# Transformer block: self-attention, cross-attention, top-2 expert feed-forward, layer norms

A Trainium2 kernel in raw Bass, and a series of changes to it. Each change is traced through the code, then its result is given.

The kernel runs in phases, among them `project`, `attend`, `norm_route`, `experts` and `combine`, each with one instruction stream per engine and explicit semaphores. In `norm_route` a loop of `B` = 4 passes handles `TB` = 8 tiles of 128 tokens per pass, normalises them, adds cross-attention and scatters `pay` rows into per-expert regions of `xe_dram`. `experts` walks `FFN_TILES` = 72 tiles in groups of `U` = 4 with rotating buffers, and `combine` adds the weighted expert rows and normalises again. A `Line` gives an engine one semaphore: `emit` adds 1 per operation in a fixed order, and other engines wait for the count of a named operation. `Ticks` objects count DMA completions and other single steps in the same way.

## The inputs

The reference program's inputs, by name, type and shape:

~~~text
x: float32 [4, 1024, 256]
ctx_1024: float32 [4, 77, 256]
L0_attn_w_q: float32 [256, 256]
L0_attn_w_k: float32 [256, 256]
L0_attn_w_v: float32 [256, 256]
L0_attn_w_o: float32 [256, 256]
L0_xattn_Wq: float32 [256, 256]
L0_xattn_bq: float32 [256]
L0_xattn_Wk: float32 [256, 256]
L0_xattn_bk: float32 [256]
L0_xattn_Wv: float32 [256, 256]
L0_xattn_bv: float32 [256]
L0_ffn_gate_w: float32 [256, 8]
L0_ffn_gate_b: float32 [8]
L0_ffn_w1: float32 [8, 256, 1024]
L0_ffn_b1: float32 [8, 1024]
L0_ffn_w2: float32 [8, 1024, 256]
L0_ffn_b2: float32 [8, 256]
~~~

## The kernel

This version passes the check below. Parts that the changes do not touch are left out, as marked.

~~~python
from contextlib import ExitStack
import numpy as np
import concourse.bass as bass
from concourse import mybir
F32, BF16 = mybir.dt.float32, mybir.dt.bfloat16
I32, U32 = mybir.dt.int32, mybir.dt.uint32
ALU, ACT, AX = mybir.AluOpType, mybir.ActivationFunctionType, mybir.AxisListType
P = 128
B, S, D = 4, 1024, 256
C = 77
H, HD = 16, 16
NE, F = 8, 1024
KD = D // P
TB = S // P
NT = B * TB
FT = F // P
NH = B * H
EPS = 1e-5
Q_PARTS = "hhhmml"
K_PARTS = "hmlhmh"
STACK = 16 * len(Q_PARTS)
FULL = STACK + 3
ROWS_E = B * S + P
FFN_TILES = 2 * NT + NE
SPARE = FFN_TILES - 2 * NT
X_ROWS = NE * ROWS_E + SPARE * P
PAYLOAD = 260
Y_ROWS = 2 * B * S + (NE + SPARE) * P
class Ticks:
    def __init__(self, sem, per=0, by=1, credit=0):
        self.sem, self.per, self.by, self.credit = sem, per, by, credit
    def value(self, it, k):
        return it * (self.per * self.by) + (k + self.credit) * self.by
    def wait(self, eng, it, k):
        v = self.value(it, k)
        if isinstance(v, int) and v <= 0:
            return
        eng.wait_ge(self.sem, v)
def build_program(nc, x, xT, wqT, wkT, wvT, woT, ctxT, cWqT, cbq, cWk, cbk, cWv, cbv,
                  gate_w, gate_b, w1, b1T, w2, b2, eye, lower, steps, out):
    top = ExitStack()
    def tools(stack):
        return (lambda n, s, d: stack.enter_context(nc.sbuf_tensor(n, s, d)),
                lambda n, s, d=F32: stack.enter_context(nc.psum_tensor(n, s, d)),
                lambda n, **kw: Ticks(stack.enter_context(nc.semaphore(n)), **kw))
    q_dram = nc.dram_tensor("q_stacks", [NH, STACK, S], BF16).ap()
    k_dram = nc.dram_tensor("k_stacks", [NH, STACK, S], BF16).ap()
    xe_dram = nc.dram_tensor("x_by_expert", [X_ROWS, PAYLOAD], F32).ap()
    ye_dram = nc.dram_tensor("y_by_token", [Y_ROWS, D], F32).ap()
    x2_dram = nc.dram_tensor("x2", [B * S, D], F32).ap()
# ... lines 51 to 99 left out
    def wait(self, eng, it, name, ago=0):
        v = (it - ago) * self.per + self.index[name] + 1 + self.credit if isinstance(it, int) else \
            it * self.per + (self.index[name] + 1 + self.credit - ago * self.per)
        if isinstance(v, int) and v <= 0:
            return
        eng.wait_ge(self.sem, v)
    def begin(self, eng):
        if self.credit:
            eng.sem_inc(self.sem, self.credit)
    def emit(self, it, ops, skip=lambda name: False):
        for name in self.order:
            if not skip(name):
                ops[name[0]](it, *name[1:]).then_inc(self.sem, 1)
def settle(eng, sem):
    eng.sem_inc(sem, 1)
# ... lines 115 to 117 left out
def project(nc, env):
    g = Names(env)
    with ExitStack() as st:
        def sb(n, s, d=F32): return st.enter_context(nc.sbuf_tensor(n, s, d))
        def ps(n, s, d=F32): return st.enter_context(nc.psum_tensor(n, s, d))
        def sem(n, **kw): return Ticks(st.enter_context(nc.semaphore(n)), **kw)
        CH = 512
        NC = S // CH
        U = 2
# ... lines 127 to 144 left out
        NQ = 4 * NC
        NV = TB // 2
# ... lines 147 to 159 left out
            def _(sp):
                sp.dma_start(w_qk[:, 0], g.wqT.rearrange("(k p) n -> p k n", p=P)).then_inc(qk_in.sem, 16)
                sp.dma_start(w_qk[:, 1], g.wkT.rearrange("(k p) n -> p k n", p=P)).then_inc(qk_in.sem, 16)
                sp.dma_start(w_v[:, :, :], g.wvT.rearrange("(k p) n -> p k n", p=P)).then_inc(v_in.sem, 16)
                for i in range(4):
                    sp.sem_inc(stored[i].sem, stored[i].value(0, 0))
                with sp.Fori(0, B // U) as it:
                    for u in range(U):
                        for j in range(4):
                            which, m = divmod(j, KD)
                            l_done.wait(sp, it, u * NQ + NC * (j + 1))
                            order, dst = ((Q_PARTS, g.q_dram), (K_PARTS, g.k_dram))[which]
                            head = (it * U + u) * H + m * (H // KD)
                            for r, name in enumerate(order):
                                sp.dma_start(dst[bass.ds(head, H // KD), 16 * r:16 * r + 16, :],
                                             part[:, j, "hml".index(name), :]).then_inc(stored[j].sem, 16)
                for i in range(4):
                    stored[i].wait(sp, B // U - 1, U)
# ... lines 178 to 258 left out
            def _(pool):
                with pool.Fori(0, B // U) as it:
                    for u in range(U):
                        qk_done.wait(pool, it, (u + 1) * NQ - U * NQ)
                        v_done.wait(pool, it, (u + 1) * NV - U * NV)
                        for k in range(KD):
                            pool.dma_start(xs[:, u, k, :], g.xT[k * P:(k + 1) * P, bass.ds((it * U + u) * S, S)]
                                           ).then_inc(x_in[u].sem, 16)
# ... lines 267 to 315 left out
def attend(nc, env):
    g = Names(env)
    LEAD = 14
    U = 4
    UN = U * TB
    IT = NH // U
    HALF = S // 2
    SCALE = float(HD) ** -0.5
    VW = 32
    with ExitStack() as st:
        def sb(n, s, d=F32): return st.enter_context(nc.sbuf_tensor(n, s, d))
        def ps(n, s, d=F32): return st.enter_context(nc.psum_tensor(n, s, d))
        def sem(n, **kw): return Ticks(st.enter_context(nc.semaphore(n)), **kw)
# ... lines 329 to 347 left out
        POOL_OPS = 6
# ... lines 349 to 366 left out
        with nc.Block() as block:
            @block.sync
            def _(sp):
                sp.dma_start(g.w1_sb[:, :, :, :].rearrange("p e k f -> p (e k) f"),
                             g.w1.rearrange("e (k p) f -> p (e k) f", p=P)).then_inc(g.w1_in.sem, 16)
                def load(it, i):
                    b_done.wait(sp, it, 2 * TB * (i - U + 1))
                    head = it * U + i
                    sp.dma_start(qs[i % U][0:STACK, :], g.q_dram[bass.ds(head, 1)].rearrange("h r t -> (h r) t")
                                 ).then_inc(loaded[i % U].sem, 16)
                    sp.dma_start(ks[i % U][0:STACK, :], g.k_dram[bass.ds(head, 1)].rearrange("h r t -> (h r) t")
                                 ).then_inc(loaded[i % U].sem, 16)
                def rows(it, i):
                    parts_out.wait(sp, it, i + 1)
                    sp.dma_start(qs[i % U][STACK:FULL, :], neg_rows[i % 2][:, :]).then_inc(rows_in[i % U].sem, 16)
                for i in range(3):
                    load(0, i)
                rows(0, 0)
                def body(it):
                    for i in range(U):
                        if there(it, i + 3):
                            load(it, i + 3)
                        if there(it, i + 1):
                            rows(it, i + 1)
                over(sp, body)
            @block.gpsimd
            def _(pool):
                one = g.ones[:, :]
                set_up.wait(pool, 0, U + 3)
                g.made.wait(pool, 0, 4)
                def chain(it, i, j, op):
                    pool_step.wait(pool, it, POOL_OPS * i + j)
                    op().then_inc(pool_step.sem, 1)
                def values(it, i):
                    pv_done.wait(pool, it, TB * (i - 1))
                    chain(it, i, 0, lambda: pool.tensor_tensor(
                        vs[i % 2][:, :, 0:HD], g.v_all[:, bass.ds(it * U + i, 1)].rearrange("p h t d -> p (h t) d"),
                        one.rearrange("p (t d) -> p t d", t=TB), ALU.mult))
                def split(it, i):
                    max_done.wait(pool, it, TB * (i + 1))
                    parts_t.wait(pool, it, i - 1)
                    dst, src = neg_parts[i % 2], mx[i % 2][:, :]
                    chain(it, i, 1, lambda: pool.tensor_tensor(neg[:, :], src, minus[:, :], ALU.mult))
                    chain(it, i, 2, lambda: pool.tensor_tensor(dst[:, 0, :], neg[:, :], one[:, 0:TB], ALU.mult))
                    chain(it, i, 3, lambda: pool.tensor_tensor(left[:, :], neg[:, :], dst[:, 0, :], ALU.subtract))
                    chain(it, i, 4, lambda: pool.tensor_tensor(dst[:, 1, :], left[:, :], one[:, 0:TB], ALU.mult))
                    chain(it, i, 5, lambda: pool.tensor_tensor(dst[:, 2, :], left[:, :], dst[:, 1, :], ALU.subtract))
                values(0, 0)
                split(0, 0)
                def body(it):
                    for i in range(U):
                        if there(it, i + 1):
                            values(it, i + 1)
                            split(it, i + 1)
                over(pool, body)
            @block.tensor
            def _(pe):
# ... lines 424 to 467 left out
                g.made.wait(pe, 0, 4)
                set_up.wait(pe, 0, U + 2)
                for n in range(TB):
                    score_max(0, n)
# ... lines 472 to 518 left out
            def _(dve):
# ... lines 520 to 525 left out
                def normalise(it, i):
                    o_t.wait(dve, it, i + 1)
                    tile = po[i % 2][:, D:2 * D].rearrange("p (t j d) -> p t j d", t=2, j=4)
                    r = rec[i % 2][:, :].rearrange("p (j t) -> p t j", j=4)
                    dve.reciprocal(r, tile[:, :, :, HD]).then_inc(rec_done.sem, 1)
                    rec_done.wait(dve, it, i + 1)
                    dst = g.attn[:, bass.ds(it * U + i, 1)].rearrange("p h (j t) d -> p t (h j) d", j=4)
                    dve.tensor_tensor(dst, tile[:, :, :, 0:HD],
                                      r.rearrange("p t (j o) -> p t j o", o=1).to_broadcast([P, 2, 4, HD]),
                                      ALU.mult).then_inc(norm_done.sem, 1)
                for i in range(U):
                    dve.memset(ks[i][STACK:FULL, :], 1.0).then_inc(set_up.sem, 1)
                for i in range(2):
                    dve.memset(vs[i][:, :, HD:VW], 1.0).then_inc(set_up.sem, 1)
                dve.memset(minus[:, :], -1.0).then_inc(set_up.sem, 1)
                for n in range(LEAD):
                    maxima(0, n)
# ... lines 543 to 551 left out
def norm_route(nc, env):
    g = Names(env)
    G = TB // 2
    BETA = D ** -0.5
    with ExitStack() as st:
        def sb(n, s, d=F32): return st.enter_context(nc.sbuf_tensor(n, s, d))
        def ps(n, s, d=F32): return st.enter_context(nc.psum_tensor(n, s, d))
        def sem(n): return st.enter_context(nc.semaphore(n))
# ... lines 560 to 592 left out
        T = range(TB)
# ... lines 594 to 616 left out
        x_in, scattered, x2_out = sem("nr_x_in"), sem("scattered"), sem("x2_out")
        payload_free, payload_left = sem("payload_free"), sem("payload_left")
        set_up, table_step, pads_in, spare_in = (sem(n) for n in ("nr_set_up", "table_step", "pads_in", "spare_in"))
        SC = 16 * 2 * TB
        with nc.Block() as block:
            @block.sync
            def _(sp):
                sp.dma_start(g.w2_sb[:, :, :, :].rearrange("p e f d -> p (e f) d"),
                             g.w2.rearrange("e (f p) d -> p (e f) d", p=P)).then_inc(g.w2_in.sem, 16)
                sp.sem_inc(x2_out, 16)
                with sp.Fori(0, B) as it:
                    dve_l.wait(sp, it, ("mix", TB - 1), ago=1)
                    sp.dma_start(xt[:, :, :], g.x.rearrange("(b t p) d -> p b t d", p=P, t=TB)
                                 [:, bass.ds(it, 1)].rearrange("p b t d -> p (b t) d")).then_inc(x_in, 16)
                    dve_l.wait(sp, it, ("norm_2", TB - 1))
                    sp.dma_start(g.x2_dram.rearrange("(b t p) d -> p b t d", p=P, t=TB)
                                 [:, bass.ds(it, 1)].rearrange("p b t d -> p (b t) d"), pay[0][:, :, 0:D]).then_inc(x2_out, 16)
                sp.wait_ge(x2_out, 16 * B + 16)
                sp.wait_ge(table_step, 2)
                at_row = NE * ROWS_E
                sp.dma_start(g.xe_dram[at_row:at_row + SPARE * P, :].rearrange("(k p) d -> p k d", p=P),
                             pay[1][:, 0:SPARE, :]).then_inc(spare_in, 16)
                sp.wait_ge(spare_in, 16)
            @block.tensor
            def _(pe):
                def turn(src, i, t):
                    for k in range(KD):
                        mm = pe.transpose(pT[i][:, k, :], src[:, k * P:(k + 1) * P], g.ident[:, :])
                    return mm
                def turn_a(it, t):
                    act_l.wait(pe, it, ("gather", t))
                    if t >= 2:
                        act_l.wait(pe, it, ("copy_a", t - 2))
                    return turn(at[t % 2], t % 2, t)
                def product(out, src, rhs, last=None):
                    for k in range(KD):
                        mm = pe.matmul(out, src[:, k, :], rhs(k), start=k == 0, stop=last is None and k == KD - 1)
# ... lines 654 to 656 left out
                def proj(it, t):
                    act_l.wait(pe, it, ("copy_a", t))
                    if t >= 2:
                        dve_l.wait(pe, it, ("add", t - 2))
                    return product(pO[t % 2][:, :], turned[t % 2], lambda k: g.woT_sb[:, k, :])
                def turn_1(it, t):
                    dve_l.wait(pe, it, ("norm_1", t))
                    act_l.wait(pe, it, ("copy_1", t - 2) if t >= 2 else ("copy_a", TB - 2 + t))
                    return turn(xt[:, t], t % 2, t)
                def score(it, t):
                    act_l.wait(pe, it, ("copy_1", t))
                    if t >= 2:
                        act_l.wait(pe, it, ("soft", t - 2))
                    return product(pS[t % 2][:, :], turned[t % 2], lambda k: g.fold[:, k, bass.ds(it * C, C)],
                                   g.fold_b[:, bass.ds(it * C, C)])
                def turn_p(it, t):
                    act_l.wait(pe, it, ("soft", t))
                    if t:
                        act_l.wait(pe, it, ("copy_p", t - 1))
                    return pe.transpose(pPT[:, :], pr[t % 2][:, :], g.ident[:, :])
                def cross(it, t):
                    act_l.wait(pe, it, ("copy_p", t))
                    dve_l.wait(pe, it, ("mix", t - 2) if t >= 2 else ("add", TB - 2 + t))
                    return pe.matmul(pO[t % 2][:, :], prT[t % 2][:, :],
                                     g.cv[:, bass.ds(it, 1), :].rearrange("c b d -> c (b d)"), start=True, stop=True)
                def turn_2(it, t):
                    dve_l.wait(pe, it, ("norm_2", t))
                    act_l.wait(pe, it, ("copy_2", t - 2) if t >= 2 else ("copy_1", TB - 2 + t))
                    return turn(pay[0][:, t], t % 2, t)
                def gate(it, t):
                    act_l.wait(pe, it, ("copy_2", t))
                    if t == 0:
                        dve_l.wait(pe, it, ("pos",), ago=1)
                    return product(pG[:, 0, t, :], turned[t % 2], lambda k: g.gate_sb[:, k, :], g.gate_b_sb[:, :])
                def rank(it):
                    dve_l.wait(pe, it, ("both",))
                    return pe.matmul(pG[:, 1].rearrange("p t e -> p (t e)"), g.below[:, :],
                                     both[:, :, :].rearrange("p t e -> p (t e)"), start=True, stop=True)
# ... lines 695 to 701 left out
            def _(act):
                def gather(it, t):
                    pe_l.wait(act, it, ("turn_a", t - 2) if t >= 2 else ("turn_a", TB - 2 + t), ago=0 if t >= 2 else 1)
                    return act.copy(at[t % 2][:, :].rearrange("p (h d) -> p h d", h=H),
                                    g.attn[:, bass.ds(it * H, H), t, :])
                def take(t, user, ago=0):
                    return act.copy(turned[t % 2][:, :, :], pT[t % 2][:, :, :])
                def copy_a(it, t):
                    pe_l.wait(act, it, ("turn_a", t))
                    pe_l.wait(act, it, ("proj", t - 2) if t >= 2 else ("gate", TB - 2 + t), ago=0 if t >= 2 else 1)
                    return take(t, "proj")
                def copy_1(it, t):
                    pe_l.wait(act, it, ("turn_1", t))
                    pe_l.wait(act, it, ("score", t - 2) if t >= 2 else ("proj", TB - 2 + t))
                    return take(t, "score")
                def copy_2(it, t):
                    pe_l.wait(act, it, ("turn_2", t))
                    pe_l.wait(act, it, ("gate", t - 2) if t >= 2 else ("score", TB - 2 + t))
                    return take(t, "gate")
                def soft(it, t):
                    dve_l.wait(act, it, ("neg", t))
                    pe_l.wait(act, it, ("turn_p", t - 2) if t >= 2 else ("turn_p", TB - 2 + t), ago=0 if t >= 2 else 1)
                    return act.activation(pr[t % 2][:, :], pS[t % 2][:, :], ACT.Exp, scale=BETA,
                                          bias=cneg[:, t:t + 1], accum_out=csum[:, t:t + 1])
                def copy_p(it, t):
                    pe_l.wait(act, it, ("turn_p", t))
                    pe_l.wait(act, it, ("cross", t - 2) if t >= 2 else ("cross", TB - 2 + t), ago=0 if t >= 2 else 1)
                    return act.copy(prT[t % 2][:, :], pPT[:, :])
                def second(it, t):
                    dve_l.wait(act, it, ("norm_2", t))
                    if t == 0:
                        act.wait_ge(payload_free, it + 1)
                    return act.copy(pay[1][:, t, 0:D], pay[0][:, t, 0:D])
                def gap_exp(it):
                    dve_l.wait(act, it, ("gap",))
                    return act.activation(gap_e[:, :], gap[:, :], ACT.Exp)
                act_l.begin(act)
                with act.Fori(0, B) as it:
                    act_l.emit(it, locals())
            @block.vector
            def _(dve):
                def add(it, t):
                    pe_l.wait(dve, it, ("proj", t))
                    if t == 0:
                        dve.wait_ge(x_in, it * 16 + 16)
                    return dve.tensor_tensor(xt[:, t], pO[t % 2][:, :], xt[:, t], ALU.add)
                def stat(src, t):
                    return dve.bn_stats(stats[:, t, :], src)
                def stat_1(it, t):
                    dve_l.wait(dve, it, ("add", t))
                    return stat(xt[:, t], t)
                def aggr_1(it, t):
                    dve_l.wait(dve, it, ("stat_1", t))
                    if t == 0:
                        pool_l.wait(dve, it, ("rstd", 2, 1), ago=1)
                    settle(dve, g.settled)
                    return dve.bn_aggr(mv[:, t, :], stats[:, t, :])
                def normalise(it, n, t, dst, src):
                    pool_l.wait(dve, it, ("rstd", n, t // G))
                    return dve.tensor_scalar(dst, src, mv[:, t, 0:1], rstd[:, t:t + 1], ALU.subtract, ALU.mult)
                def norm_1(it, t):
                    return normalise(it, 1, t, xt[:, t], xt[:, t])
                def max(it, t):
                    pe_l.wait(dve, it, ("score", t))
                    if t < 2:
                        act_l.wait(dve, it, ("soft", TB - 2 + t), ago=1)
                    return dve.tensor_reduce(cmax[:, t:t + 1], pS[t % 2][:, :], AX.X, ALU.max)
                def neg(it, t):
                    dve_l.wait(dve, it, ("max", t))
                    return dve.tensor_scalar(cneg[:, t:t + 1], cmax[:, t:t + 1], -BETA, None, ALU.mult)
                def rec(it, t):
                    act_l.wait(dve, it, ("soft", t))
                    return dve.reciprocal(crec[:, t:t + 1], csum[:, t:t + 1])
                def mix(it, t):
                    dve_l.wait(dve, it, ("rec", t))
                    pe_l.wait(dve, it, ("cross", t))
                    if t == 0:
                        dve.wait_ge(payload_free, it + 1)
                        dve.wait_ge(x2_out, it * 16 + 16)
                    return dve.scalar_tensor_tensor(pay[0][:, t, 0:D], pO[t % 2][:, :], crec[:, t:t + 1], xt[:, t],
                                                    ALU.mult, ALU.add)
                def stat_2(it, t):
                    dve_l.wait(dve, it, ("mix", t))
                    return stat(pay[0][:, t, 0:D], t)
                def aggr_2(it, t):
                    dve_l.wait(dve, it, ("stat_2", t))
                    settle(dve, g.settled)
                    return dve.bn_aggr(mv[:, t, :], stats[:, t, :])
                def norm_2(it, t):
                    return normalise(it, 2, t, pay[0][:, t, 0:D], pay[0][:, t, 0:D])
                def row(it, i):
                    return dve.tensor_scalar(pay[i][:, :, D].bitcast(I32), g.step_c[:, bass.ds(it * TB + g.col["token"].start, TB)],
                                             float(i), None, ALU.add)
                def logits(it):
                    pe_l.wait(dve, it, ("gate", TB - 1))
                    return dve.tensor_copy(lg[:, :, :], pG[:, 0])
                def top_(it, t):
                    if t == 0:
                        dve_l.wait(dve, it, ("logits",))
                        settle(dve, g.settled)
                    return dve.max(top[:, t, :], lg[:, t, :])
                def top_i_(it, t):
                    dve_l.wait(dve, it, ("top", t))
                    settle(dve, g.settled)
                    return dve.max_index(top_i[:, t, :], top[:, t, :], lg[:, t, :])
                def top_f_(it):
                    dve_l.wait(dve, it, ("top_i", TB - 1))
                    return dve.tensor_copy(top_f[:, :, :], top_i[:, :, 0:2])
                def by_expert(ap):
# ... lines 811 to 813 left out
                def hot_(it, i):
                    dve_l.wait(dve, it, ("top_f",))
                    return dve.tensor_tensor(hot[i][:, :, :], by_expert(top_f[:, :, i]), by_tile(g.step_c[:, g.col["iota8"]]),
                                             ALU.is_equal)
                def both_(it):
                    dve_l.wait(dve, it, ("hot", 1))
                    return dve.tensor_tensor(both[:, :, :], hot[0][:, :, :], hot[1][:, :, :], ALU.add)
                def gap_(it):
                    act_l.wait(dve, it, ("gap_exp",), ago=1)
                    return dve.tensor_tensor(gap[:, :], top[:, :, 1], top[:, :, 0], ALU.subtract)
                def base_(it, t):
                    if t == 0:
                        dve_l.wait(dve, it, ("base", TB), ago=1)
                        return dve.tensor_copy(base[:, 0, :], g.run[:, :])
                    pe_l.wait(dve, it, ("total",))
                    dve_l.wait(dve, it, ("base", t - 1))
                    dst = g.run[:, :] if t == TB else base[:, t, :]
                    return dve.tensor_tensor(dst, base[:, t - 1, :], pG[:, 2, t - 1, :], ALU.add)
                def pos_(it):
                    dve_l.wait(dve, it, ("base", TB))
                    return dve.tensor_tensor(pos[:, :, :], pG[:, 1], base[:, 0:TB, :], ALU.add)
                def region(it):
                    dve_l.wait(dve, it, ("pos",))
                    return dve.tensor_tensor(pos[:, :, :], pos[:, :, :], by_tile(g.step_c[:, g.col["region"]]), ALU.add)
                def pick(it, i):
                    dve_l.wait(dve, it, ("sum", 0) if i else ("region",))
                    return dve.tensor_tensor(picked[:, :, :], pos[:, :, :], hot[i][:, :, :], ALU.mult)
                def sum_(it, i):
                    dve_l.wait(dve, it, ("pick", i))
                    return dve.tensor_reduce(pos_f[:, i, :], picked[:, :, :], AX.X, ALU.add)
                def pos_i_(it):
                    dve_l.wait(dve, it, ("sum", 1))
                    return dve.tensor_copy(pos_i[:, :, :], pos_f[:, :, :])
                def weights(i, it):
                    return g.c_sum[:, i, bass.ds(it * TB, TB)]
                def one_plus(it):
                    act_l.wait(dve, it, ("gap_exp",))
                    return dve.tensor_scalar(gap[:, :], gap_e[:, :], 1.0, None, ALU.add)
                def w_first(it):
                    dve_l.wait(dve, it, ("one_plus",))
                    return dve.reciprocal(weights(0, it), gap[:, :])
                def w_second(it):
                    dve_l.wait(dve, it, ("w_first",))
                    return dve.tensor_tensor(weights(1, it), gap_e[:, :], weights(0, it), ALU.mult)
                ops = dict(locals())
                ops.update({n[:-1]: f for n, f in list(ops.items()) if n.endswith("_") and callable(f)})
                dve_l.begin(dve)
                dve.memset(eps[:, :], EPS).then_inc(set_up, 1)
                for i in range(2):
                    dve.memset(pay[i][:, :, D:PAYLOAD], 0.0).then_inc(set_up, 1)
                dve.wait_ge(set_up, 3)
                with dve.Fori(0, B) as it:
                    dve_l.emit(it, ops)
                dve.wait_ge(payload_free, B + 1)
                dve.wait_ge(x2_out, 16 * B + 16)
                tile_table(dve, g, st, nc, pay, pos_i, xt, table_step)
            @block.gpsimd
            def _(pool):
# ... lines 872 to 877 left out
                pool_l.begin(pool)
                pool.wait_ge(set_up, 3)
                pool.sem_inc(payload_free, 1)
                with pool.Fori(0, B) as it:
                    pool_l.emit(it, {"var": var, "rstd": rstd_})
                    dve_l.wait(pool, it, ("pos_i",))
                    act_l.wait(pool, it, ("second", TB - 1))
                    settle(pool, payload_left)
                    for i in range(2):
                        for t in T:
                            pool.indirect_dma_start(g.xe_dram, bass.IndirectOffsetOnAxis(pos_i[:, i, t:t + 1], 0),
                                                    pay[i][:, t, :], None, bounds_check=X_ROWS - 1).then_inc(scattered, 16)
                    pool.wait_ge(scattered, it * SC + SC)
                    pool.sem_inc(payload_free, 1)
                pool.wait_ge(table_step, 2)
# ... lines 893 to 896 left out
def tile_table(dve, g, st, nc, pay, pos_i, xt, ready):
    def sb(n, s, d=F32): return st.enter_context(nc.sbuf_tensor(n, s, d))
    step = Ticks(st.enter_context(nc.semaphore("table_ops")))
    T = FFN_TILES
# ... lines 901 to 909 left out
    def then(ins):
# ... lines 911 to 913 left out
        step.wait(dve, 0, n)
    def wide(ap, left):
        return (ap.rearrange("p (t o) -> p t o", o=1) if left else ap.rearrange("p (o e) -> p o e", o=1)).to_broadcast([P, T, NE])
    lane = g.step_c[:, g.col["token"].start:g.col["token"].start + 1]
# ... lines 918 to 935 left out
def experts(nc, env):
    g = Names(env)
    U = 4
    IT = FFN_TILES // U
    HALF = F // 2
    with ExitStack() as st:
        def sb(n, s, d=F32): return st.enter_context(nc.sbuf_tensor(n, s, d))
        def ps(n, s, d=F32): return st.enter_context(nc.psum_tensor(n, s, d))
        def sem(n): return st.enter_context(nc.semaphore(n))
# ... lines 945 to 953 left out
        pHT = ps("pHT", [P, FT, P])
        pY = [ps(f"pY{i}", [P, D]) for i in range(2)]
        R = range(U)
        pe_l = Line(sem("ex_pe"), [x for u in R for x in (("turn_h", u), ("up", u + 1), ("turn_x", u + 2), ("down", u))], credit=False)
        act_l = Line(sem("ex_act"), [x for u in R for x in (("relu", u), ("copy_x", u + 2))], credit=False)
        dve_l = Line(sem("ex_dve"), [x for u in R for x in (("hidden", u + 1), ("keep", u + 2), ("result", u))], credit=False)
        x_in = [Ticks(sem(f"xg_in{i}"), per=1, by=16) for i in R]
        out = [Ticks(sem(f"y_out{i}"), per=1, by=16) for i in R]
        b2_in = sem("b2_in")
        settled_pool, settled_sp = sem("settled_pool"), sem("settled_sp")
        HEAD = {"pe": 3, "act": 2, "dve": 3}
        def wait(eng, line, ahead, it, kind, tile):
            lag = {"up": 1, "turn_x": 2, "copy_x": 2, "hidden": 1, "keep": 2}.get(kind, 0)
            d, u = divmod(tile - lag, U)
            if isinstance(it, int) and it + d < 0:
                v = early[(kind, tile)]
            elif isinstance(it, int) and it + d == IT - 1:
                v = ahead + (IT - 1) * line.per + 1 + sum(
                    exists(IT - 1, n[1]) for n in line.order[:line.index[(kind, u + lag)]])
            else:
                v = (it + d) * line.per + line.index[(kind, u + lag)] + 1 + ahead if isinstance(it, int) else \
                    it * line.per + (d * line.per + line.index[(kind, u + lag)] + 1 + ahead)
            eng.wait_ge(line.sem, v)
        early = {("turn_x", 0): 1, ("turn_x", 1): 2, ("up", 0): 3, ("copy_x", 0): 1, ("copy_x", 1): 2,
                 ("keep", 0): 1, ("keep", 1): 2, ("hidden", 0): 3}
        w_pe = lambda eng, it, kind, tile: wait(eng, pe_l, HEAD["pe"], it, kind, tile)
        w_act = lambda eng, it, kind, tile: wait(eng, act_l, HEAD["act"], it, kind, tile)
        w_dve = lambda eng, it, kind, tile: wait(eng, dve_l, HEAD["dve"], it, kind, tile)
        def exists(it, tile):
            return not isinstance(it, int) or 0 <= it * U + tile < FFN_TILES
        def over(eng, line, ops):
            for it in (0, None, IT - 1):
                if it is None:
# ... lines 987 to 990 left out
        def number(eng, it, tile, which):
            top = X_ROWS - P if which == 0 else NE - 1
            return eng.value_load(g.table[0:1, which, bass.ds(it * U + tile, 1)], min_val=0, max_val=top)
        with nc.Block() as block:
            @block.sync
            def _(sp):
                sp.dma_start(b2_sb[:, :, :].rearrange("p e d -> p (e d)"),
                             g.b2.rearrange("(a e) d -> a (e d)", a=1).to_broadcast([P, NE * D])).then_inc(b2_in, 16)
                def load(it, tile):
                    row = number(sp, it, tile, 0)
                    if exists(it, tile - U):
                        w_dve(sp, it, "keep", tile - U)
                        settle(sp, settled_sp)
                        w_pe(sp, it, "turn_x", tile - U)
                        settle(sp, settled_sp)
                    sp.dma_start(xg[tile % U][:, :], g.xe_dram[bass.ds(row, P), :]).then_inc(x_in[tile % U].sem, 16)
                for t in range(3):
                    load(0, t)
                for it in (0, None, IT - 1):
                    if it is None:
                        with sp.Fori(1, IT - 1) as it:
                            for u in R:
                                load(it, u + 3)
                    else:
                        for u in R:
                            if exists(it, u + 3):
                                load(it, u + 3)
# ... lines 1018 to 1061 left out
            def _(act):
                def copy_x(it, tile):
                    w_pe(act, it, "turn_x", tile)
                    if exists(it, tile - 2):
                        w_pe(act, it, "up", tile - 2)
                    return act.copy(xgT[tile % 2][:, :, :], pX[tile % 2][:, :, :])
                def relu(it, tile):
                    e = number(act, it, tile, 1)
                    w_pe(act, it, "turn_h", tile)
                    if exists(it, tile - 2):
                        w_pe(act, it, "down", tile - 2)
                    for f in range(FT):
                        ins = act.activation(hT[tile % 2][:, f, :], pHT[:, f, :], ACT.Relu,
                                             bias=g.b1_sb[:, bass.ds(e * FT + f, 1)])
                    return ins
                copy_x(0, 0).then_inc(act_l.sem, 1)
                copy_x(0, 1).then_inc(act_l.sem, 1)
                over(act, act_l, locals())
            @block.vector
            def _(dve):
                def hidden(it, tile):
                    w_pe(dve, it, "up", tile)
                    if exists(it, tile - 1):
                        w_pe(dve, it, "turn_h", tile - 1)
                    return dve.tensor_copy(h[:, :], pH[:, :])
                def keep(it, tile):
                    x_in[tile % U].wait(dve, it, tile // U + 1)
                    if exists(it, tile - U):
                        out[tile % U].wait(dve, it, tile // U)
                    return dve.tensor_copy(y_row[tile % U][:, :], xg[tile % U][:, D:D + 1].bitcast(I32))
                def result(it, tile):
                    e = number(dve, it, tile, 1)
                    w_pe(dve, it, "down", tile)
                    if exists(it, tile - 2):
                        out[(tile - 2) % U].wait(dve, it, (tile - 2) // U + 1)
                    return dve.tensor_tensor(y[tile % 2][:, :], pY[tile % 2][:, :],
                                             b2_sb[:, bass.ds(e, 1), :].rearrange("p e d -> p (e d)"), ALU.add)
                dve.wait_ge(b2_in, 16)
                keep(0, 0).then_inc(dve_l.sem, 1)
                keep(0, 1).then_inc(dve_l.sem, 1)
                hidden(0, 0).then_inc(dve_l.sem, 1)
                over(dve, dve_l, locals())
            @block.gpsimd
            def _(pool):
                def scatter(it, tile):
                    w_dve(pool, it, "result", tile)
                    settle(pool, settled_pool)
                    pool.indirect_dma_start(g.ye_dram, bass.IndirectOffsetOnAxis(y_row[tile % U][:, :], 0),
                                            y[tile % 2][:, :], None, bounds_check=Y_ROWS - 1).then_inc(out[tile % U].sem, 16)
                for it in (0, None, IT - 1):
                    if it is None:
                        with pool.Fori(1, IT - 1) as it:
                            for u in R:
                                scatter(it, u)
                    else:
                        for u in R:
                            scatter(it, u)
                for o in out:
                    o.wait(pool, IT - 1, 1)
def combine(nc, env):
    g = Names(env)
    GT, U = 4, 2
    IT = NT // GT // U
    with ExitStack() as st:
        def sb(n, s, d=F32): return st.enter_context(nc.sbuf_tensor(n, s, d))
        def sem(n): return st.enter_context(nc.semaphore(n))
# ... lines 1128 to 1133 left out
        eps = sb("c_eps", [P, GT])
        R, T = range(U), range(GT)
        dve_l = Line(sem("cb_dve"), [x for u in R for x in
                     [("sum", i, u, t) for i in range(2) for t in T] + [("stat", u, t) for t in T]
                     + [("aggr", u, t) for t in T] + ([("norm", u - 1, t) for t in T] if u else [])]
                     + [("norm", U - 1, t) for t in T])
        pool_l = Line(sem("cb_pool"), [(k, u) for u in R for k in ("var", "rstd")])
        loaded = [Ticks(sem(f"cb_in{u}"), per=1, by=32) for u in R]
        stored = [Ticks(sem(f"cb_out{u}"), per=1, by=16, credit=1) for u in R]
        set_up, settled_sp = sem("cb_set_up"), sem("cb_settled_sp")
        def rows(dram, it, u):
            return dram.rearrange("(g t p) d -> p g t d", p=P, t=GT)[:, bass.ds(it * U + u, 1)].rearrange("p g t d -> p (g t) d")
        with nc.Block() as block:
            @block.sync
            def _(sp):
                for s in stored:
                    sp.sem_inc(s.sem, 16)
                y_rows = g.ye_dram[0:2 * B * S, :].rearrange("(n two) d -> n (two d)", two=2)
                with sp.Fori(0, IT) as it:
                    for u in R:
                        stored[u].wait(sp, it, 0)
                        settle(sp, settled_sp)
                        dve_l.wait(sp, it, ("norm", u, GT - 1), ago=1)
                        sp.dma_start(xr[u][:, :, :], rows(g.x2_dram, it, u)).then_inc(loaded[u].sem, 16)
                        sp.dma_start(yr[u][:, :, :, :].rearrange("p t s d -> p t (s d)"), rows(y_rows, it, u)).then_inc(loaded[u].sem, 16)
            @block.scalar
            def _(act):
                with act.Fori(0, IT) as it:
                    for u in R:
                        dve_l.wait(act, it, ("norm", u, GT - 1))
                        act.dma_start(rows(g.out, it, u), xr[u][:, :, :]).then_inc(stored[u].sem, 16)
                for s in stored:
                    s.wait(act, IT - 1, 1)
            @block.vector
            def _(dve):
                def sum_(it, i, u, t):
                    if i == 0 and t == 0:
                        loaded[u].wait(dve, it, 1)
                    if i:
                        dve_l.wait(dve, it, ("sum", 0, u, t))
                    return dve.scalar_tensor_tensor(xr[u][:, t, :], yr[u][:, t, i, :],
                                                    g.c_sum[:, i, bass.ds((it * U + u) * GT + t, 1)], xr[u][:, t, :],
                                                    ALU.mult, ALU.add)
                def stat(it, u, t):
                    dve_l.wait(dve, it, ("sum", 1, u, t))
                    return dve.bn_stats(stats[:, t, :], xr[u][:, t, :])
                def aggr(it, u, t):
# ... lines 1181 to 1190 left out
                dve_l.begin(dve)
                dve.memset(eps[:, :], EPS).then_inc(set_up, 1)
                with dve.Fori(0, IT) as it:
                    dve_l.emit(it, {"sum": sum_, "stat": stat, "aggr": aggr, "norm": norm})
            @block.gpsimd
            def _(pool):
                def var(it, u):
                    dve_l.wait(pool, it, ("aggr", u, GT - 1))
                    return pool.tensor_tensor(dev[u][:, :], mv[u][:, :, 1], eps[:, :], ALU.add)
                def rstd_(it, u):
                    pool_l.wait(pool, it, ("var", u))
                    return pool.tensor_tensor(rstd[u][:, :], dev[u][:, :], g.neg_half[:, 0:GT], ALU.pow)
                pool_l.begin(pool)
                pool.wait_ge(set_up, 1)
                with pool.Fori(0, IT) as it:
                    pool_l.emit(it, {"var": var, "rstd": rstd_})
def kernel(**inputs):
# ... lines 1208 to 1235 left out
    given = {n: nc.dram_tensor(n, v.shape, mybir.dt.from_np(v.dtype), kind="ExternalInput").ap()
             for n, v in arrays.items()}
    out = nc.dram_tensor("out", (B * S, D), F32, kind="ExternalOutput").ap()
# ... lines 1239 to 1242 left out
~~~

## The check

Each version is built for the chip and then run in the instruction-level simulator with its race detector on. The run must end, and the outputs must be finite and agree with the reference within bounds. A version can fail by a data race (a PSUM bank conflict among them), a semaphore race, a deadlock, NaN or inf, wrong values, a read of memory that it has not written, or a refusal by the build. The simulator fills memory that was never written with NaN and refuses most reads of bytes that still belong to an earlier tile.

## Change 1, to the kernel above

~~~diff
--- before.py
+++ after.py
@@ -623,7 +623,6 @@
             def _(sp):
                 sp.dma_start(g.w2_sb[:, :, :, :].rearrange("p e f d -> p (e f) d"),
                              g.w2.rearrange("e (f p) d -> p (e f) d", p=P)).then_inc(g.w2_in.sem, 16)
-                sp.sem_inc(x2_out, 16)
                 with sp.Fori(0, B) as it:
                     dve_l.wait(sp, it, ("mix", TB - 1), ago=1)
                     sp.dma_start(xt[:, :, :], g.x.rearrange("(b t p) d -> p b t d", p=P, t=TB)
@@ -730,7 +729,7 @@
                 def second(it, t):
                     dve_l.wait(act, it, ("norm_2", t))
                     if t == 0:
-                        act.wait_ge(payload_free, it + 1)
+                        act.wait_ge(scattered, it * SC + 16)
                     return act.copy(pay[1][:, t, 0:D], pay[0][:, t, 0:D])
                 def gap_exp(it):
                     dve_l.wait(act, it, ("gap",))
@@ -754,7 +753,6 @@
                     dve_l.wait(dve, it, ("stat_1", t))
                     if t == 0:
                         pool_l.wait(dve, it, ("rstd", 2, 1), ago=1)
-                    settle(dve, g.settled)
                     return dve.bn_aggr(mv[:, t, :], stats[:, t, :])
                 def normalise(it, n, t, dst, src):
                     pool_l.wait(dve, it, ("rstd", n, t // G))
~~~

The change drops the opening `sp.sem_inc(x2_out, 16)`, makes `second` wait on `scattered` at `it * SC + 16` instead of `payload_free`, and removes the `settle` in `aggr_1`. Two things are to be checked: whether `x2_out` can reach the value `mix` awaits before the store that follows `norm_2`, and whether `scattered` can reach its value before `second` runs, with earlier reads of `pay[1]` finished.

`x2_out` is fed by the sync engine's store of `pay[0][:, :, 0:D]`, 16 per pass, and that store stands behind `dve_l.wait(sp, it, ("norm_2", TB - 1))`. `mix` at `t == 0` meets `payload_free`, which `pool.sem_inc(payload_free, 1)` has raised to 1, and then asks `dve.wait_ge(x2_out, it * 16 + 16)`: in pass 0 that is 16 against 0. The store reads all eight tiles after a wait on the last `norm_2`, so `norm_2` of tile 0 comes before it, and that one normalises what `mix` of tile 0 writes, through `stat_2` and `aggr_2`. The circle is closed: `mix` waits for the store, the store for `norm_2`, `norm_2` for `mix`.

`second` holds another fault. In pass 0 it wants `scattered` at 16, while gpsimd issues the first scatter only after `act_l.wait(pool, it, ("second", TB - 1))`. Its preceding wait on `("norm_2", t)` cannot be met before `mix`, so the `x2_out` circle is met first. The dropped `settle` only adds to `g.settled`. Vector, sync, scalar and gpsimd all stop in pass 0.

Verdict: it deadlocks.

Result: the version deadlocked.

~~~text
DeadlockException: Deadlock detected!
simulate(): machine quiescent with 11 timeline(s) still parked — deadlock:
  Core 0: DVE waits for SP, SP waits for DVE.
  The program has branches, so an instruction said to be still to come may never run.
  Core 0: DVE is stuck at I-5077 (TensorScalarPtr, kernel.py:779): x2_out (Sem151) is 0 and must be >= 16. SP I-4042 (DMACopy, kernel.py:631) would add 16, but SP is stuck at it.
  Core 0: SP is stuck at I-4042 (DMACopy, kernel.py:631): nr_dve (Sem147) is 172 and must be >= 219. DVE I-4903 (TensorTensor, kernel.py:746) adds 1 on each pass of its loop, and DVE is stuck in that loop at I-5077; 130 more instructions would add to it.
[cut]
~~~

## Change 2, to the kernel above

~~~diff
--- before.py
+++ after.py
@@ -960,7 +960,7 @@
         x_in = [Ticks(sem(f"xg_in{i}"), per=1, by=16) for i in R]
         out = [Ticks(sem(f"y_out{i}"), per=1, by=16) for i in R]
         b2_in = sem("b2_in")
-        settled_pool, settled_sp = sem("settled_pool"), sem("settled_sp")
+        settled_pool = sem("settled_pool")
         HEAD = {"pe": 3, "act": 2, "dve": 3}
         def wait(eng, line, ahead, it, kind, tile):
             lag = {"up": 1, "turn_x": 2, "copy_x": 2, "hidden": 1, "keep": 2}.get(kind, 0)
@@ -1000,9 +1000,7 @@
                     row = number(sp, it, tile, 0)
                     if exists(it, tile - U):
                         w_dve(sp, it, "keep", tile - U)
-                        settle(sp, settled_sp)
                         w_pe(sp, it, "turn_x", tile - U)
-                        settle(sp, settled_sp)
                     sp.dma_start(xg[tile % U][:, :], g.xe_dram[bass.ds(row, P), :]).then_inc(x_in[tile % U].sem, 16)
                 for t in range(3):
                     load(0, t)
@@ -1140,7 +1138,7 @@
         pool_l = Line(sem("cb_pool"), [(k, u) for u in R for k in ("var", "rstd")])
         loaded = [Ticks(sem(f"cb_in{u}"), per=1, by=32) for u in R]
         stored = [Ticks(sem(f"cb_out{u}"), per=1, by=16, credit=1) for u in R]
-        set_up, settled_sp = sem("cb_set_up"), sem("cb_settled_sp")
+        set_up = sem("cb_set_up")
         def rows(dram, it, u):
             return dram.rearrange("(g t p) d -> p g t d", p=P, t=GT)[:, bass.ds(it * U + u, 1)].rearrange("p g t d -> p (g t) d")
         with nc.Block() as block:
@@ -1152,7 +1150,6 @@
                 with sp.Fori(0, IT) as it:
                     for u in R:
                         stored[u].wait(sp, it, 0)
-                        settle(sp, settled_sp)
                         dve_l.wait(sp, it, ("norm", u, GT - 1), ago=1)
                         sp.dma_start(xr[u][:, :, :], rows(g.x2_dram, it, u)).then_inc(loaded[u].sem, 16)
                         sp.dma_start(yr[u][:, :, :, :].rearrange("p t s d -> p t (s d)"), rows(y_rows, it, u)).then_inc(loaded[u].sem, 16)
~~~

The change removes every `settle` on the sync engine in `experts` and `combine`, together with both `settled_sp` semaphores. Two things are to be checked: whether the `keep` and `turn_x` waits in `load` alone order the DMA into `xg[tile % U]` after that buffer's last readers, and whether the `stored[u]` and `norm` waits alone order the loads of `xr[u]` and `yr[u]` after their last uses.

`U` is 4, so the tile that `xg[tile % U]` held before is `tile - U`. Vector reads it in `keep` through `xg[tile % U][:, D:D + 1]`, and the PE reads it in `turn_x`. `load` waits for both counts: for tile 6 in pass 0 it asks `dve_l` for 3 + 1 + 1 = 5, which `keep` of tile 2 supplies, and `pe_l` for 3 + 2 + 1 = 6, which `turn_x` of tile 2 supplies. The Trainium skill's DMA page places semaphore waits on the issuing sequencer, before dispatch. The DMA is therefore issued after both reads, and the `sem_inc` inside `settle` added nothing to that.

In `combine` the scalar engine's store reads `xr[u]` and adds 16 to `stored[u]`. Sync needs 16·it + 16, which is the opening 16 plus all `it` earlier stores in full. `dve_l` lists 40 operations per pass: the eight sums for `u` = 0 are entries 1 to 8 and `("norm", 0, 3)` is entry 36; for `u` = 1 they are entries 17 to 24 and 40. Vector's sums on `xr[u]` and `yr[u]` thus precede the awaited norm, and the loads follow every earlier use.

Verdict: it passes the check.

Result: the version passed the check.

## Change 3, on top of change 2

This one passes the check and is taken as given; later changes start from it.

~~~diff
--- before.py
+++ after.py
@@ -960,7 +960,7 @@
         x_in = [Ticks(sem(f"xg_in{i}"), per=1, by=16) for i in R]
         out = [Ticks(sem(f"y_out{i}"), per=1, by=16) for i in R]
         b2_in = sem("b2_in")
-        settled_pool = sem("settled_pool")
+        settled_pool, settled_sp = sem("settled_pool"), sem("settled_sp")
         HEAD = {"pe": 3, "act": 2, "dve": 3}
         def wait(eng, line, ahead, it, kind, tile):
             lag = {"up": 1, "turn_x": 2, "copy_x": 2, "hidden": 1, "keep": 2}.get(kind, 0)
@@ -1001,6 +1001,7 @@
                     if exists(it, tile - U):
                         w_dve(sp, it, "keep", tile - U)
                         w_pe(sp, it, "turn_x", tile - U)
+                        settle(sp, settled_sp)
                     sp.dma_start(xg[tile % U][:, :], g.xe_dram[bass.ds(row, P), :]).then_inc(x_in[tile % U].sem, 16)
                 for t in range(3):
                     load(0, t)
~~~

## Change 4, on top of change 3

~~~diff
--- before.py
+++ after.py
@@ -730,7 +730,7 @@
                 def second(it, t):
                     dve_l.wait(act, it, ("norm_2", t))
                     if t == 0:
-                        act.wait_ge(payload_free, it + 1)
+                        act.wait_ge(scattered, it * SC + 16)
                     return act.copy(pay[1][:, t, 0:D], pay[0][:, t, 0:D])
                 def gap_exp(it):
                     dve_l.wait(act, it, ("gap",))
@@ -754,7 +754,6 @@
                     dve_l.wait(dve, it, ("stat_1", t))
                     if t == 0:
                         pool_l.wait(dve, it, ("rstd", 2, 1), ago=1)
-                    settle(dve, g.settled)
                     return dve.bn_aggr(mv[:, t, :], stats[:, t, :])
                 def normalise(it, n, t, dst, src):
                     pool_l.wait(dve, it, ("rstd", n, t // G))
@@ -776,7 +775,7 @@
                     dve_l.wait(dve, it, ("rec", t))
                     pe_l.wait(dve, it, ("cross", t))
                     if t == 0:
-                        dve.wait_ge(payload_free, it + 1)
+                        dve.wait_ge(scattered, it * SC + 16)
                         dve.wait_ge(x2_out, it * 16 + 16)
                     return dve.scalar_tensor_tensor(pay[0][:, t, 0:D], pO[t % 2][:, :], crec[:, t:t + 1], xt[:, t],
                                                     ALU.mult, ALU.add)
@@ -785,7 +784,6 @@
                     return stat(pay[0][:, t, 0:D], t)
                 def aggr_2(it, t):
                     dve_l.wait(dve, it, ("stat_2", t))
-                    settle(dve, g.settled)
                     return dve.bn_aggr(mv[:, t, :], stats[:, t, :])
                 def norm_2(it, t):
                     return normalise(it, 2, t, pay[0][:, t, 0:D], pay[0][:, t, 0:D])
~~~

The change makes `second` and `mix` wait on `scattered` at `it * SC + 16` in place of `payload_free`, and removes the `settle` calls from `aggr_1` and `aggr_2`. Two things are to be checked: whether `bn_aggr` still reads `stats` and overwrites `mv` in order, and whether `scattered` can reach the awaited value before the writes to `pay`, with the previous pass's scatters finished.

`aggr_1` keeps `dve_l.wait(dve, it, ("stat_1", t))` and `aggr_2` keeps the wait on `stat_2`, so `bn_aggr` reads finished `stats`; `settle` only added to `g.settled`. `aggr_2` overwrites `mv[:, t, :]` after `mix` of that tile, whose chain back through `cross`, `soft` and `score` begins at `norm_1`, the earlier reader. `aggr_1` of the next pass waits for `("rstd", 2, 1)`. This place holds.

`scattered` rises by 16 per scatter, and a pass issues 2·8 = 16 of them, so `SC` is 256. Earlier passes supply `it * SC`; the awaited `it * SC + 16` needs a scatter of the current pass. In pass 0 `mix` of tile 0 therefore wants 16 against 0, and vector stops. Gpsimd issues that scatter only after `pool_l.emit`, then `dve_l.wait(pool, it, ("pos_i",))` and the wait on `second`. `second` waits for `norm_2`, which normalises what `mix` writes, and the `rstd` of that norm inside `pool_l.emit` needs `aggr_2` of the same rows. So gpsimd waits for vector and vector for gpsimd. The same wait in `second` is a second fault, but it lies behind `norm_2`, so `mix` blocks first.

Verdict: it deadlocks.

Result: the version deadlocked.

~~~text
DeadlockException: Deadlock detected!
simulate(): machine quiescent with 10 timeline(s) still parked — deadlock:
  Core 0: DVE waits for PL, PL waits for DVE.
  The program has branches, so an instruction said to be still to come may never run.
  Core 0: DVE is stuck at I-5079 (EventSemaphore, just before kernel.py:780): scattered (Sem150) is 0 and must be >= 16. PL I-5545 (DMACopy, kernel.py:886) would add 16, but comes 11 instructions after I-5521, where PL is stuck; 15 more instructions would add to it.
  Core 0: PL is stuck at I-5521 (TensorTensor, kernel.py:872): nr_dve (Sem147) is 172 and must be >= 198. DVE I-4904 (TensorTensor, kernel.py:747) adds 1 on each pass of its loop, and DVE is stuck in that loop at I-5079; 130 more instructions would add to it.
[cut]
~~~
